# A change to a kernel

A Trainium2 kernel in Tile for eight cores. Each change is traced through the code before it is run; then its result is given, and at the end why.

## The inputs

From the reference program:

~~~python
kernel_name = 'mk_flamingo_gated_d2_seqx_r4_f7f0a2'
~~~

The reference program's inputs, by name, type and shape, before any split over the cores:

~~~text
x: bfloat16 [8, 256, 256]
ctx_1024: bfloat16 [8, 120, 256]
mask_Bx1x1xS2_ff0: bfloat16 [8, 1, 1, 120]
g_xattn: bfloat16 [2]
g_ffn: bfloat16 [2]
L0_xattn_Wq: bfloat16 [256, 256]
L0_xattn_bq: bfloat16 [256]
L0_xattn_Wk: bfloat16 [256, 256]
L0_xattn_bk: bfloat16 [256]
L0_xattn_Wv: bfloat16 [256, 256]
L0_xattn_bv: bfloat16 [256]
L0_xattn_Wo: bfloat16 [256, 256]
L0_xattn_bo: bfloat16 [256]
L0_ffn_router_w: bfloat16 [256, 8]
L0_ffn_w_gate: bfloat16 [8, 256, 688]
L0_ffn_w_up: bfloat16 [8, 256, 688]
L0_ffn_w_down: bfloat16 [8, 688, 256]
L1_xattn_Wq: bfloat16 [256, 256]
L1_xattn_bq: bfloat16 [256]
L1_xattn_Wk: bfloat16 [256, 256]
L1_xattn_bk: bfloat16 [256]
L1_xattn_Wv: bfloat16 [256, 256]
L1_xattn_bv: bfloat16 [256]
L1_xattn_Wo: bfloat16 [256, 256]
L1_xattn_bo: bfloat16 [256]
L1_ffn_router_w: bfloat16 [8, 256]
L1_ffn_w1_all: bfloat16 [8, 256, 256]
L1_ffn_w2_all: bfloat16 [8, 256, 256]
~~~

## The kernel

This version passes the check below.

~~~python
from concourse import bass, mybir
from concourse.libnrt import get_dma_mask_from_physical, logical_to_physical_core_id
from concourse.libnrt import PhysicalAddress
F32 = mybir.dt.float32
BF = mybir.dt.bfloat16
HF = mybir.dt.float16
ACT = mybir.ActivationFunctionType
ALU = mybir.AluOpType
AX = mybir.AxisListType
POOL = mybir.EngineType.Pool
ALL8 = ("core_a", "core_b", "hbm")
P = 128
NK = 120
I0 = 688
HS = 1.0 / 64
def input_shard_spec():
    return {
        "x": (ALL8, None, None),
        "ctx_1024": (ALL8, None, None),
        "mask_Bx1x1xS2_ff0": (ALL8, None, None, None),
    }
def kernel(tc, ins, outs):
    nc = tc.nc
    V, S, G, T = nc.vector, nc.scalar, nc.gpsimd, nc.tensor
    out = outs[0]
    with (
        tc.sbuf_pool(name="const", bufs=1) as cp,
        tc.sbuf_pool(name="work", bufs=2) as wp,
        tc.psum_pool(name="ring", bufs=6) as rp,
        tc.psum_pool(name="down", bufs=2) as dp,
    ):
        def ring(shape, dt=F32):
            return rp.tile(shape, dt, tag="r", name="r")
        X = cp.tile([P, 2, 256], BF, name="X")
        xin = ins["x"][:, :, :].rearrange("o (t p) d -> p (o t) d", p=P)
        for t in range(2):
            nc.sync.dma_start(X[:, t, :], xin[:, t, :])
        ctx = cp.tile([NK, 256], BF, name="ctx")
        nc.scalar.dma_start(ctx[:], ins["ctx_1024"][0, :, :])
        def load_w(name, eng):
            t = cp.tile([P, 2, 256], BF, name=name)
            eng.dma_start(t[:], ins[name][:, :].rearrange("(c p) n -> p c n", p=P))
            return t
        rows = cp.tile([1, 8, 256], BF, name="rows")
        W = {}
        W["k0"] = load_w("L0_xattn_Wk", nc.sync)
        W["q0"] = load_w("L0_xattn_Wq", nc.scalar)
        W["v0"] = load_w("L0_xattn_Wv", nc.sync)
        W["o0"] = load_w("L0_xattn_Wo", nc.scalar)
        bias_names = [f"L{l}_xattn_b{c}" for l in range(2) for c in "qkvo"]
        for i, n in enumerate(bias_names):
            nc.gpsimd.dma_start(rows[:, i, :], ins[n][:].unsqueeze(0))
        mrow = cp.tile([1, NK], BF, name="mrow")
        nc.gpsimd.dma_start(mrow[:], ins["mask_Bx1x1xS2_ff0"][0, 0, :, :])
        gin = cp.tile([P, 4], BF, name="gin")
        nc.gpsimd.dma_start(gin[:, 0:2], ins["g_xattn"][:].partition_broadcast(P))
        nc.gpsimd.dma_start(gin[:, 2:4], ins["g_ffn"][:].partition_broadcast(P))
        RW0 = cp.tile([P, 2, 8], BF, name="RW0")
        nc.gpsimd.dma_start(RW0[:], ins["L0_ffn_router_w"][:, :].rearrange("(c p) e -> p c e", p=P))
        RW1r = cp.tile([8, 256], BF, name="RW1r")
        nc.gpsimd.dma_start(RW1r[:], ins["L1_ffn_router_w"][:, :])
        WG, WU, WD = [], [], []
        def load_expert(e):
            g = cp.tile([P, 2, I0], BF, name=f"WG{e}")
            u = cp.tile([P, 2, I0], BF, name=f"WU{e}")
            d = cp.tile([P, 6, 256], BF, name=f"WD{e}")
            nc.sync.dma_start(g[:], ins["L0_ffn_w_gate"][e, :, :].rearrange("(c p) n -> p c n", p=P))
            nc.sync.dma_start(u[:], ins["L0_ffn_w_up"][e, :, :].rearrange("(c p) n -> p c n", p=P))
            wd = ins["L0_ffn_w_down"]
            nc.sync.dma_start(d[:, 0:4, :], wd[e, 0:512, :].rearrange("(c p) n -> p c n", p=P))
            nc.sync.dma_start(d[0:112, 4, :], wd[e, 512:624, :])
            nc.sync.dma_start(d[0:64, 5, :], wd[e, 624:688, :])
            nc.gpsimd.memset(d[64:128, 5, :], 0.0)
            WG.append(g)
            WU.append(u)
            WD.append(d)
        ident = cp.tile([P, P], BF, name="ident")
        G.memset(ident[:], 0.0)
        G.affine_select(out=ident[:], in_=ident[:], compare_op=ALU.not_equal, fill=1.0, base=0,
                        pattern=[[-1, P]], channel_multiplier=1)
        identh = cp.tile([P, P], HF, name="identh")
        V.tensor_copy(identh[:], ident[:])
        sel32 = cp.tile([P, 4], F32, name="sel32")
        V.tensor_reduce(out=sel32[:], in_=ident[:].rearrange("p (j r) -> p r j", r=32)[:, 0:4, :],
                        axis=AX.X, op=ALU.add)
        SEL = cp.tile([P, 4, P], BF, name="SEL")
        V.tensor_copy(SEL[:], sel32[:].unsqueeze(2).to_broadcast([P, 4, P]))
        mhalf = cp.tile([P, 1], F32, name="mhalf")
        G.memset(mhalf[:], -0.5)
        ones = cp.tile([1, P], BF, name="ones")
        G.memset(ones[:], 1.0)
        ones16 = cp.tile([1, P], BF, name="ones16")
        G.memset(ones16[:], 0.0)
        G.memset(ones16[:].rearrange("o (j r) -> o j r", r=32)[:, :, 16:17], 1.0)
        mneg = cp.tile([1, NK], BF, name="mneg")
        V.tensor_scalar(mneg[:], mrow[:], -4.0e9, None, op0=ALU.mult)
        tg = cp.tile([P, 4], F32, name="tg")
        S.activation(tg[:], gin[:], ACT.Tanh)
        tgs = cp.tile([P, 4], F32, name="tgs")
        V.tensor_scalar(tgs[:], tg[:], 1.0 / HS, None, op0=ALU.mult)
        NMX = []
        for i in range(2):
            t = cp.tile([P, P], BF, name=f"NMX{i}")
            G.memset(t[:], 0.0)
            NMX.append(t)
        brow = cp.tile([1, 4, 512], BF, name="brow")
        G.memset(brow[:], 0.0)
        for i, src in enumerate((0, 1, 4, 5)):
            V.tensor_copy(brow[:, i, :].rearrange("o (h r) -> o h r", r=32)[:, :, 0:16],
                          rows[:, src, :].rearrange("o (h r) -> o h r", r=16))
        G.memset(brow[:, 0, :].rearrange("o (h r) -> o h r", r=32)[:, :, 16:17], 1.0)
        bps = ring([P, 16])
        for i in range(4):
            for g in range(4):
                T.matmul(bps[:, i * 4 + g:i * 4 + g + 1], lhsT=brow[:, i, g * P:(g + 1) * P], rhs=ones[:, 0:1],
                         start=True, stop=True)
        bP = cp.tile([P, 16], F32, name="bP")
        V.tensor_copy(bP[:], bps[:])
        boB = []
        for l in range(2):
            ps = ring([P, 256])
            T.matmul(ps[:], lhsT=ones[:], rhs=rows[:, 4 * l + 3, :], start=True, stop=True)
            t = cp.tile([P, 256], F32, name=f"boB{l}")
            V.tensor_scalar(t[:], ps[:], tg[:, l:l + 1], None, op0=ALU.mult)
            boB.append(t)
        ctxT = cp.tile([P, 2, NK], BF, name="ctxT")
        tp = ring([P, 2, NK], BF)
        for c in range(2):
            T.transpose(tp[:, c, :], ctx[:, c * P:(c + 1) * P], ident[0:NK, 0:NK])
        V.tensor_copy(ctxT[:], tp[:])
        def pad_weight(dst, src):
            G.memset(dst[:], 0.0)
            G.tensor_copy(dst[:].rearrange("p c (h r) -> p c h r", r=32)[:, :, :, 0:16],
                          src[:].rearrange("p c (h r) -> p c h r", r=16))
        KT, VA, WQ, WO = [None, None], [None, None], [None, None], [None, None]
        def kv_setup(l, wk_pad, wv):
            kps = ring([P, 4, NK])
            for g in range(4):
                for c in range(2):
                    T.matmul(kps[:, g, :], lhsT=wk_pad[:, c, g * P:(g + 1) * P], rhs=ctxT[:, c, :],
                             start=c == 0, stop=(c == 1 and l == 1))
                if l == 0:
                    T.matmul(kps[:, g, :], lhsT=ones16[:], rhs=mneg[:], start=False, stop=True)
            kt = cp.tile([P, 4, P], BF, name=f"KT{l}")
            G.memset(kt[:, :, NK:P], 0.0)
            boff = 4 + 8 * l
            V.tensor_tensor(kt[:, :, 0:NK], kps[:], bP[:, boff:boff + 4].unsqueeze(2).to_broadcast([P, 4, NK]),
                            op=ALU.add)
            KT[l] = kt
            vps = ring([NK, 256])
            for c in range(2):
                T.matmul(vps[:], lhsT=ctxT[:, c, :], rhs=wv[:, c, :], start=c == 0, stop=False)
            T.matmul(vps[:], lhsT=ones[:, 0:NK], rhs=rows[:, 4 * l + 2, :], start=False, stop=True)
            va = cp.tile([NK, 16, 17], HF, name=f"VA{l}")
            G.memset(va[:, :, 16:17], 1.0)
            V.tensor_copy(va[:, :, 0:16], vps[:].rearrange("k (h r) -> k h r", r=16))
            VA[l] = va
        wk0 = cp.tile([P, 2, 512], BF, name="wk0")
        pad_weight(wk0, W["k0"])
        wq0 = cp.tile([P, 2, 512], BF, name="wq0")
        pad_weight(wq0, W["q0"])
        kv_setup(0, wk0, W["v0"])
        WQ[0], WO[0] = wq0, W["o0"]
        def layernorm_T(x):
            st = wp.tile([P, 6], F32, name="bnst", tag="bnst")
            V.bn_stats(st[:], x)
            mv = wp.tile([P, 2], F32, name="bnmv", tag="bnmv")
            V.bn_aggr(mv[:], st[:])
            ve = wp.tile([P, 1], F32, name="ve", tag="ve")
            V.tensor_scalar(ve[:], mv[:, 1:2], 1e-5, None, op0=ALU.add)
            rs = wp.tile([P, 1], F32, name="rs", tag="rs")
            G.tensor_tensor(rs[:], ve[:], mhalf[:], op=ALU.pow)
            xn = wp.tile([P, 256], HF, name="xn", tag="xn")
            V.tensor_scalar(xn[:], x, mv[:, 0:1], rs[:], op0=ALU.subtract, op1=ALU.mult)
            ps = ring([P, 2, P], HF)
            for c in range(2):
                T.transpose(ps[:, c, :], xn[:, c * P:(c + 1) * P], identh[:])
            xt = wp.tile([P, 2, P], HF, name="xT", tag="xT", bufs=4)
            V.tensor_copy(xt[:], ps[:])
            return xt
        def attention(l, x, hx, name):
            xt = layernorm_T(x)
            xr = wp.tile([P, 256], F32, name="xr", tag="xr")
            G.tensor_tensor(xr[:], x, boB[l][:], op=ALU.add)
            qps = ring([P, 4, P])
            for g in range(4):
                for c in range(2):
                    T.matmul(qps[:, g, :], lhsT=WQ[l][:, c, g * P:(g + 1) * P], rhs=xt[:, c, :],
                             start=c == 0, stop=c == 1)
            qt = wp.tile([P, 4, P], HF, name="QT", tag="QT")
            V.tensor_tensor(qt[:], qps[:], bP[:, 8 * l:8 * l + 4].unsqueeze(2).to_broadcast([P, 4, P]), op=ALU.add)
            nmx = NMX[hx]
            for j in range(4):
                r = slice(32 * j, 32 * j + 32)
                sps = ring([P, 4, NK])
                for g in range(4):
                    T.matmul(sps[:, g, :], lhsT=qt[r, g, :], rhs=KT[l][r, g, 0:NK], start=True, stop=True)
                V.tensor_reduce(out=nmx[:, 32 * j:32 * j + 4], in_=sps[:], axis=AX.X, op=ALU.max, negate=True)
            mps = ring([P, P], BF)
            T.transpose(mps[:], nmx[:], ident[:])
            nmt = wp.tile([P, P], BF, name="NMT", tag="NMT")
            V.tensor_copy(nmt[:], mps[:])
            pt = wp.tile([NK, 4, 4, P], HF, name="PT", tag="PT")
            for j in range(4):
                r = slice(32 * j, 32 * j + 32)
                sps = ring([P, 4, P])
                for g in range(4):
                    T.matmul(sps[:, g, :], lhsT=KT[l][r, g, :], rhs=qt[r, g, :], start=True, stop=False)
                    T.matmul(sps[:, g, :], lhsT=SEL[r, g, :], rhs=nmt[r, :], start=False, stop=True)
                S.activation(pt[:, j, :, :], sps[0:NK, :, :], ACT.Exp, scale=0.25)
            ops = ring([P, 16, 17])
            for h in range(16):
                T.matmul(ops[:, h, :], lhsT=pt[:, h % 4, h // 4, :], rhs=VA[l][:, h, :], start=True, stop=True)
            rec = wp.tile([P, 16, 1], F32, name="rec", tag="rec")
            V.reciprocal(rec[:], ops[:, :, 16:17])
            on = wp.tile([P, 16, 16], HF, name="on", tag="on")
            V.tensor_tensor(on[:], ops[:, :, 0:16], rec[:].to_broadcast([P, 16, 16]), op=ALU.mult)
            tps = ring([P, 2, P], HF)
            onf = on[:].rearrange("p h r -> p (h r)")
            for c in range(2):
                T.transpose(tps[:, c, :], onf[:, c * P:(c + 1) * P], identh[:])
            ot = wp.tile([P, 2, P], HF, name="OT", tag="OT")
            V.tensor_copy(ot[:], tps[:])
            aps = ring([P, 256])
            for c in range(2):
                T.matmul(aps[:], lhsT=ot[:, c, :], rhs=WO[l][:, c, :], start=c == 0, stop=c == 1)
            x1 = cp.tile([P, 256], F32, name=f"x1_{name}")
            V.scalar_tensor_tensor(out=x1[:], in0=aps[:], scalar=tg[:, l:l + 1], in1=xr[:], op0=ALU.mult, op1=ALU.add)
            return x1
        def router(l, xt, rw, name):
            lps = ring([P, 8])
            for c in range(2):
                T.matmul(lps[:], lhsT=xt[:, c, :], rhs=rw[:, c, :], start=c == 0, stop=c == 1)
            mx = wp.tile([P, 8], F32, name="mx", tag="mx")
            lg = wp.tile([P, 8], F32, name="lg", tag="lg")
            V.tensor_copy(lg[:], lps[:])
            V.max(mx[:], lg[:])
            d = wp.tile([P, 8], F32, name="d", tag="d")
            V.tensor_scalar(d[:], lg[:], mx[:, 0:1], None, op0=ALU.subtract)
            t = wp.tile([P, 8], F32, name="t", tag="t")
            S.activation(t[:], d[:], ACT.Tanh, scale=-0.5)
            num = wp.tile([P, 8], F32, name="num", tag="num")
            V.tensor_scalar(num[:], t[:], -1.0, 1.0, op0=ALU.mult, op1=ALU.add)
            den = wp.tile([P, 8], F32, name="den", tag="den")
            V.tensor_scalar(den[:], t[:], 1.0, None, op0=ALU.add)
            V.reciprocal(den[:], den[:])
            e = wp.tile([P, 8], F32, name="e", tag="e")
            z = wp.tile([P, 1], F32, name="z", tag="z")
            V.scalar_tensor_tensor(out=e[:], in0=num[:], scalar=1.0, in1=den[:], op0=ALU.mult, op1=ALU.mult,
                                   accum_out=z[:])
            em = wp.tile([P, 8], F32, name="em", tag="em")
            s2 = wp.tile([P, 1], F32, name="s2", tag="s2")
            V.scalar_tensor_tensor(out=em[:], in0=lg[:], scalar=mx[:, 1:2], in1=e[:], op0=ALU.is_ge, op1=ALU.mult,
                                   accum_out=s2[:])
            if l == 0:
                V.scalar_tensor_tensor(out=s2[:], in0=z[:], scalar=1e-6, in1=s2[:], op0=ALU.mult, op1=ALU.add)
            V.reciprocal(s2[:], s2[:])
            c = cp.tile([P, 8], F32, name=f"c_{name}")
            V.tensor_scalar(c[:], em[:], s2[:], tgs[:, 2 + l:3 + l], op0=ALU.mult, op1=ALU.mult)
            return c
        def hmul(o, a, b):
            V.scalar_tensor_tensor(out=o, in0=a, scalar=HS, in1=b, op0=ALU.mult, op1=ALU.mult)
        def ffn0_expert(e, xt, c, acc_in, acc_out):
            wg, wu, wd = WG[e], WU[e], WD[e]
            def proj(dst, w, lo):
                for k in range(2):
                    T.matmul(dst, lhsT=w[:, k, lo:lo + P], rhs=xt[:, k, :], start=k == 0, stop=k == 1)
            hs = []
            for u in range(2):
                ps = ring([P, 4, P])
                for i in range(2):
                    proj(ps[:, i, :], wg, (2 * u + i) * P)
                for i in range(2):
                    proj(ps[:, 2 + i, :], wu, (2 * u + i) * P)
                s = wp.tile([P, 2, P], F32, name="silu", tag="silu", bufs=3)
                S.activation(s[:], ps[:, 0:2, :], ACT.Silu)
                h = wp.tile([P, 2, P], HF, name="h", tag="h", bufs=4)
                hmul(h[:], s[:], ps[:, 2:4, :])
                hs += [h[:, 0, :], h[:, 1, :]]
            ps = ring([P, 3, P])
            proj(ps[:, 0, :], wg, 512)
            for k in range(2):
                T.matmul(ps[0:64, 1, :], lhsT=wg[:, k, 624:688], rhs=xt[:, k, :], start=k == 0, stop=k == 1)
            for k in range(2):
                T.matmul(ps[64:128, 1, :], lhsT=wu[:, k, 624:688], rhs=xt[:, k, :], start=k == 0, stop=k == 1)
            proj(ps[:, 2, :], wu, 512)
            s = wp.tile([P, 2, P], HF, name="silu2", tag="silu2", bufs=3)
            S.activation(s[:], ps[:, 0:2, :], ACT.Silu)
            h = wp.tile([P, P], HF, name="h4", tag="h4", bufs=3)
            hmul(h[:], s[:, 0, :], ps[:, 2, :])
            hmul(s[0:64, 1, :], s[0:64, 1, :], ps[64:128, 1, :])
            hs += [h[:, :], s[:, 1, :]]
            dps = dp.tile([P, 256], F32, tag="d", name="d")
            for i in range(6):
                n = 112 if i == 4 else P
                T.matmul(dps[:], lhsT=hs[i][0:n], rhs=wd[0:n, i, :], start=i == 0, stop=i == 5)
            V.scalar_tensor_tensor(out=acc_out, in0=dps[:], scalar=c[:, e:e + 1], in1=acc_in, op0=ALU.mult, op1=ALU.add)
        def ffn1_expert(e, xt, c, acc_in, acc_out):
            ps = ring([P, 2, P])
            for i in range(2):
                for k in range(2):
                    T.matmul(ps[:, i, :], lhsT=W1[:, e, k, i * P:(i + 1) * P], rhs=xt[:, k, :], start=k == 0, stop=k == 1)
            r = wp.tile([P, 2, P], F32, name="relu", tag="relu", bufs=3)
            S.activation(r[:], ps[:], ACT.Relu)
            h = wp.tile([P, 2, P], HF, name="hr", tag="hr", bufs=3)
            hmul(h[:], r[:], ps[:])
            dps = dp.tile([P, 256], F32, tag="d", name="d")
            for i in range(2):
                T.matmul(dps[:], lhsT=h[:, i, :], rhs=W2[:, e, i, :], start=i == 0, stop=i == 1)
            V.scalar_tensor_tensor(out=acc_out, in0=dps[:], scalar=c[:, e:e + 1], in1=acc_in, op0=ALU.mult, op1=ALU.add)
        x1 = [attention(0, X[:, t, :], t, f"0{t}") for t in range(2)]
        for e in range(4):
            load_expert(e)
        for n, k in (("L1_xattn_Wk", "k1"), ("L1_xattn_Wq", "q1"), ("L1_xattn_Wv", "v1"), ("L1_xattn_Wo", "o1")):
            W[k] = load_w(n, nc.sync)
        for e in range(4, 8):
            load_expert(e)
        W1 = cp.tile([P, 8, 2, 256], BF, name="W1")
        W2 = cp.tile([P, 8, 2, 256], BF, name="W2")
        for e in range(0, 8, 4):
            for wt, n in ((W1, "L1_ffn_w1_all"), (W2, "L1_ffn_w2_all")):
                for k in range(2):
                    nc.sync.dma_start(wt[:, e:e + 4, k, :],
                                      ins[n][e:e + 4, k * P:(k + 1) * P, :].rearrange("e p n -> p e n"))
        def ffn0(t):
            xt = layernorm_T(x1[t][:])
            c = router(0, xt, RW0, f"r0{t}")
            for e in range(8):
                ffn0_expert(e, xt, c, x1[t][:], x1[t][:])
            return x1[t]
        def setup1():
            def transposed(src, pad):
                dst = cp.tile([P, 2, 512 if pad else 256], BF, name="wT" + str(nc.next_id()))
                if pad:
                    G.memset(dst[:], 0.0)
                for c in range(2):
                    ps = ring([P, 2, P], BF)
                    for r in range(2):
                        T.transpose(ps[:, r, :], src[:, r, c * P:(c + 1) * P], ident[:])
                    pf = ps[:].rearrange("p r n -> p (r n)")
                    if pad:
                        V.tensor_copy(dst[:, c, :].rearrange("p (h r) -> p h r", r=32)[:, :, 0:16],
                                      pf.rearrange("p (h r) -> p h r", r=16))
                    else:
                        V.tensor_copy(dst[:, c, :], pf)
                return dst
            wk = transposed(W["k1"], True)
            WQ[1] = transposed(W["q1"], True)
            wv = transposed(W["v1"], False)
            WO[1] = transposed(W["o1"], False)
            kv_setup(1, wk, wv)
            rw = cp.tile([P, 2, 8], BF, name="RW1")
            ps = ring([P, 2, 8], BF)
            for c in range(2):
                T.transpose(ps[:, c, :], RW1r[:, c * P:(c + 1) * P], ident[0:8, 0:8])
            V.tensor_copy(rw[:], ps[:])
            return rw
        x2 = [None, None]
        x3 = [None, None]
        x2[0] = ffn0(0)
        RW1 = setup1()
        x3[0] = attention(1, x2[0][:], 0, "10")
        x2[1] = ffn0(1)
        x3[1] = attention(1, x2[1][:], 1, "11")
        OUT = cp.tile([P, 2, 256], BF, name="OUT")
        def ffn1(t):
            xt = layernorm_T(x3[t][:])
            c = router(1, xt, RW1, f"r1{t}")
            for e in range(8):
                ffn1_expert(e, xt, c, x3[t][:], x3[t][:] if e < 7 else OUT[:, t, :])
        for t in range(2):
            ffn1(t)
        EV = [cp.tile([P, 7, 256], BF, name=f"EV{t}") for t in range(2)]
        for t in range(2):
            G.memset(EV[t][:], 0.0)
        ov = out[:, :, :].rearrange("b (t p) d -> p b t d", p=P)
        with tc.collective(replica_groups=[list(range(8))], shared_outs=[EV[0][:], EV[1][:]], sems=2) as cc:
            for t in range(2):
                nc.sync.dma_start(ov[:, 0, t, :], OUT[:, t, :])
                for arm in tc.SwitchCoreId([POOL], n=128):
                    me = arm.logical % 8
                    base = arm.logical - me
                    def phys(r):
                        return logical_to_physical_core_id(base + r, arm.node_id_4)
                    if me:
                        pa = PhysicalAddress.from_phys(phys(0), node_id=arm.node_id_4)
                        cc.remote_dma(EV[t][:, me - 1, :], OUT[:, t, :], remote_sem=cc.sems[t], pid=pa.pnc,
                                      routing_id=pa.rid,
                                      dma_engine_mask=get_dma_mask_from_physical(arm.pa.phys, phys(0)))
                    else:
                        n = sum(bin(get_dma_mask_from_physical(phys(r), phys(0))).count("1") for r in range(1, 8))
                        if t == 0:
                            cc.wait_entry_barrier(synchronizes=[EV[0][:], EV[1][:]])
                        cc.wait_inc(cc.sems[t], n, acquire=[EV[t][:]])
                nc.sync.dma_start(ov[:, 1:8, t, :], EV[t][:])
~~~

## The check

Each version is built for the chip and then run in the instruction-level simulator with its race detector on. The run must end, and the outputs must be finite and agree with the reference within bounds. A version can fail by a data race, a semaphore race, a deadlock, NaN or inf, wrong values, a read of memory that it has not written, or a refusal by the build. The simulator fills memory that was never written with NaN and refuses most reads of bytes that still belong to an earlier tile. Tile gives a tile its slot at its first write; tiles of one tag take their slots in the order in which the code first writes them, while other ready work may be reordered; a deadlock over slots is found when the kernel is built. The race detector takes semaphore waits and drains, with what follows from them, as order. Queue order serves between TensorE's matmuls and transposes, except in the row-tile case below; on another engine it does not order a compute instruction's write after an earlier compute instruction's read, whatever the distance. It also counts as data races, when nothing orders them, two engines on one PSUM bank and 32-partition quadrant, reads included; two matmuls from different row tiles of one tiling mode into one bank and quadrant; and two Pool instructions in which different Q7 cores both read or both write the same 16 partitions, the cores being counted from each operand's start partition. A wait on an engine's compute instruction covers its earlier compute instructions. Most reads of SBUF or PSUM bytes last written under another tensor's name are refused, padding included.

## Change 1, to the kernel above

~~~diff
--- before.py
+++ after.py
@@ -167,9 +167,8 @@
             mv = wp.tile([P, 2], F32, name="bnmv", tag="bnmv")
             V.bn_aggr(mv[:], st[:])
             ve = wp.tile([P, 1], F32, name="ve", tag="ve")
-            V.tensor_scalar(ve[:], mv[:, 1:2], 1e-5, None, op0=ALU.add)
             rs = wp.tile([P, 1], F32, name="rs", tag="rs")
-            G.tensor_tensor(rs[:], ve[:], mhalf[:], op=ALU.pow)
+            ve2 = wp.tile([P, 1], F32, name="ve2", tag="ve2"); V.tensor_scalar(ve2[:], mv[:, 1:2], 1e-5, None, op0=ALU.add); G.tensor_scalar(rs[:], ve2[:], -0.5, None, op0=ALU.pow)
             xn = wp.tile([P, 256], HF, name="xn", tag="xn")
             V.tensor_scalar(xn[:], x, mv[:, 0:1], rs[:], op0=ALU.subtract, op1=ALU.mult)
             ps = ring([P, 2, P], HF)
@@ -198,6 +197,9 @@
                 V.tensor_reduce(out=nmx[:, 32 * j:32 * j + 4], in_=sps[:], axis=AX.X, op=ALU.max, negate=True)
             mps = ring([P, P], BF)
             T.transpose(mps[:], nmx[:], ident[:])
+            mps2 = ring([P, P], F32)
+            T.matmul(mps2[:], lhsT=nmx[:, 0:1].to_broadcast([P, P]), rhs=ident[:], start=True, stop=True)
+            V.tensor_copy(wp.tile([P, P], F32, name="zz",tag="zz")[:], mps2[:])
             nmt = wp.tile([P, P], BF, name="NMT", tag="NMT")
             V.tensor_copy(nmt[:], mps[:])
             pt = wp.tile([NK, 4, 4, P], HF, name="PT", tag="PT")
~~~

### Trace

1. Hunk 1, in `layernorm_T`: the write of `ve` is dropped, leaving its `wp.tile` call. New tile `ve2` [P,1] F32, tag "ve2", two slots, is written by Vector; `rs` now comes from `G.tensor_scalar(..., -0.5, None, op0=ALU.pow)` instead of a tensor_tensor with `mhalf`.
 Hunk 2, in `attention`: new ring tile `mps2` [P,P] F32, tag "r"; a matmul with `lhsT=nmx[:, 0:1].to_broadcast([P, P])` and `rhs=ident[:]`; a Vector copy into a new `zz` tile [P,P] F32, tag "zz".

2. `ve`: does anything still read it? The only reader was the old `G.tensor_tensor(rs[:], ve[:], mhalf[:], ...)`, which is gone. A tile takes its slot at its first write, so a never-written `ve` holds none and blocks none. `mhalf` keeps its memset and loses its reader, which leaves a harmless write.

3. `ve2`: Vector writes all [P,1] of it from `mv[:, 1:2]`, which `bn_aggr` wrote, and Pool reads it next under the same name. That is a tracked cross-engine dependency, just as `ve` had. There are eight calls: attention twice per layer and an FFN twice per layer. Call 1 uses slot 0, call 2 slot 1, and call 3 reuses slot 0 after the Pool read of call 1. No later reader holds a slot, so no cycle forms.

4. Is the Pool operation legal, and is its value the same? Both operands are in SBUF, F32 and start at partition 0; no PSUM is involved. The immediate is fp32 -0.5, so rs = (var + 1e-5)^-0.5, the number `mhalf` supplied per partition. Each Q7 core works on its own 16 partitions, the same for input and output, so no cross-core overlap appears between these operands. The Trainium skill does not say whether pow is accepted in this one-input Pool form; pow itself is already used on Pool in the tensor form. A small doubt about the build remains here.

5. The matmul operands: `nmx` is BF [128,128], the broadcast has one partition step in dim 0 and step 0 over 128 columns, and `ident` is BF [128,128]. K=128, M=128, N=128; dtypes match. A zero column step lies inside the range the Trainium skill's TensorE page gives for the fast weight load, -1,023 to 1,024. Output is 128 fp32, 512 bytes, inside one 2 KiB bank.

6. Is every byte of `nmx[:, 0:1]` written? `G.memset(t[:], 0.0)` fills NMX, then j=0 of the loop writes columns 0:4 through the reduce. The matmul reads column 0 after it, RAW tracked. The third attention call writes `NMX[0]` again, and its reduce must follow this matmul's read as it follows the transpose's; the tracker sees both accesses on the same tile. Result out[m,n] = nmx[n,0], finite.

7. Ring slots: "r" has 6 and "d" has 2, together 8 banks, unchanged. First writes in one attention run: the LN transpose, qps, four score tiles, mps, mps2, four sps, ops, tps, aps. Can mps2 deadlock? At its first write mps is live, plus perhaps earlier tiles whose Vector readers need nothing later. The `zz` copy precedes the `nmt` copy in the code and waits only for the mps2 matmul, which needs `nmx`, `ident` and one slot. With mps holding one slot and older tiles draining through Vector copies or reduces, a slot is freed. The order closes.

8. PSUM hazards: mps and mps2 are two live tiles, so they sit in separate banks; the mps2 matmul and the Vector read of mps never share a bank. The matmul spans all four row groups, so it is one full-height tile, and `start=True` clears only mps2's bank. The read follows completion through the RAW dependency.

9. `zz`: Vector writes 512 bytes per partition in SBUF from one PSUM input, and nothing reads it. Four writes over two slots reuse a slot on the third call; both accessors are Vector writes, with the release tied to the earlier write. Growth is about 1 KiB with ve2's padding; the large weights, 68,608 bytes of experts plus 16,384 for W1 and W2, leave ample room under 208 KiB.

10. Output effect: `zz` and `mps2` feed nothing, and `rs` keeps its formula, so values should stay those of the base version. The riskiest new access is the Pool pow with an immediate, followed by the zero-step stationary operand; steps 4 and 5 find no rule against either. The slot order of step 7 and the RAW order of step 6 close the rest. The forecast is a pass, with the remaining risk in a build refusal.

Verdict before the run: it passes the check (chance of passing: 80 in 100).

### Result

The version was refused by the build.

~~~text
AssertionError: tensor_scalar on nc.gpsimd: op0=pow and op1=bypass must each be one of bypass, add, subtract, mult, max, min, is_equal, is_gt, is_ge, is_le, is_lt, the Pool engine's TENSOR_SCALAR op set (neuron-cc: NCC_IXCG966 "Instruction engine check failed (Pool)"; a bit-vector op pair is a Vector-engine-only form there, NCC_IBIR766). not_equal and the bit-vector ops run on nc.vector.tensor_scalar; divide, pow, mod and abs_max on neither engine's tensor_scalar
~~~

## Why change 1 failed

Another version passed the same check. Against the failing version:

~~~diff
--- before.py
+++ after.py
@@ -168,7 +168,7 @@
             V.bn_aggr(mv[:], st[:])
             ve = wp.tile([P, 1], F32, name="ve", tag="ve")
             rs = wp.tile([P, 1], F32, name="rs", tag="rs")
-            ve2 = wp.tile([P, 1], F32, name="ve2", tag="ve2"); V.tensor_scalar(ve2[:], mv[:, 1:2], 1e-5, None, op0=ALU.add); G.tensor_scalar(rs[:], ve2[:], -0.5, None, op0=ALU.pow)
+            ve2 = wp.tile([P, 1], F32, name="ve2", tag="ve2"); V.tensor_scalar(ve2[:], mv[:, 1:2], 1e-5, None, op0=ALU.add); G.tensor_tensor(rs[:], ve2[:], mhalf[:], op=ALU.pow)
             xn = wp.tile([P, 256], HF, name="xn", tag="xn")
             V.tensor_scalar(xn[:], x, mv[:, 0:1], rs[:], op0=ALU.subtract, op1=ALU.mult)
             ps = ring([P, 2, P], HF)
~~~

The build stops at the new Pool line of `layernorm_T`: `G.tensor_scalar(rs[:], ve2[:], -0.5, None, op0=ALU.pow)`. The message names `op0=pow` and `op1=bypass` (the `None` second operation) and lists the only operations that a tensor_scalar on `nc.gpsimd` may take: bypass, add, subtract, mult, max, min and five comparisons (is_equal, is_gt, is_ge, is_le, is_lt). pow is not among them, and the message adds that neither Pool's nor Vector's tensor_scalar takes it. That rule comes from the message.

Shape, dtype, memory and values play no part. The first call of `layernorm_T`, from `attention(0, X[:, 0, :], ...)`, already issues the instruction, so the refusal comes while the kernel is being built.

The one hunk of the repair puts back `G.tensor_tensor(rs[:], ve2[:], mhalf[:], op=ALU.pow)`, with the exponent read from the [P, 1] tile that `G.memset(mhalf[:], -0.5)` fills. This cures the fault: the same power is computed by an instruction form that accepts pow on Pool, as the first kernel already did. `ve2`, `mps2` and `zz` are outside that hunk or unchanged in it, and the version with them passed, so they did not cause the refusal.

On a chip. The build refuses this version, so no program exists and nothing reaches a chip.

The trace in hindsight. Step 4 went wrong. It wrote that "pow itself is already used on Pool in the tensor form" and left "a small doubt". Step 10 then said that steps 4 and 5 "find no rule against either", treating a missing rule as permission. The operation set belongs to the instruction form, so acceptance in `tensor_tensor` proves nothing for `tensor_scalar`. The printed code gave a hint: the original keeps a whole tile, `mhalf`, filled with a constant, where an immediate would have been simpler. The exact set is not in the code, but it is a checker rule that someone who knows it could apply to the printed line.

The counts of step 9 hold. It gives 68,608 bytes for the experts: per expert 2,752 + 2,752 + 3,072 = 8,576, times eight is 68,608; and its "about 1 KiB" of growth is 2 × 512 bytes for `zz` plus the padding of `ve2`. Step 8's claim of separate banks stands, and the passing version confirms no conflict under the simulator.

To carry over. When a Pool operation is moved from `tensor_tensor` to `tensor_scalar` with an immediate, check that the operation is in that form's own set; Pool's tensor_scalar does not take pow.
